# A change to a kernel

A Trainium2 kernel in raw Bass. Each change is traced through the code before it is run; then its result is given, and at the end why.

## The inputs

From the reference program:

~~~python
kernel_name = 'mk_audio_tower_d1_tok_aud1d1024_r4_da87fd'
~~~

The reference program's inputs, by name, type and shape:

~~~text
x: float32 [32, 1024]
L0_tok_W_h: float32 [512, 32]
L0_tok_b_h: float32 [512]
L0_tok_W_o: float32 [256, 512]
L0_tok_b_o: float32 [256]
L0_tok_W_r: float32 [256, 32]
L0_tok_b_r: float32 [256]
L0_attn_Wq: float32 [16, 16]
L0_attn_Wk: float32 [16, 16]
L0_attn_Wv: float32 [16, 16]
L0_attn_W_out: float32 [256, 256]
L0_attn_b_out: float32 [256]
L0_ffn_w_freq_real: float32 [256, 256]
L0_ffn_w_freq_imag: float32 [256, 256]
L0_ffn_bias: float32 [256]
~~~

## The kernel

This version passes the check below. Parts that the changes do not touch are left out, as marked.

~~~python
from contextlib import ExitStack
import concourse.bass as bass
import numpy as np
from concourse import mybir
F32 = mybir.dt.float32
BF16 = mybir.dt.bfloat16
F32R = mybir.dt.float32r
ALU = mybir.AluOpType
ACT = mybir.ActivationFunctionType
AX_X = mybir.AxisListType.X
P = 128
BATCH, LENGTH = 32, 1024
PATCH = 16
TOK = LENGTH // PATCH
TERMS = 6
TERM = PATCH + 1
STACK = TERMS * TERM
HID = 512
NC = HID // P
D = 256
HEADS, HD = 16, 16
T = BATCH * TOK // P
GROUP = 4
HALF = D // P
QUADS = 4
EPS = 1e-5
# ... lines 27 to 47 left out
FOLDED = np.concatenate([np.arange(P), [P], np.arange(D - 1, P, -1)])
def audio_tower_kernel(nc, a, out):
    with ExitStack() as ctx:
        def sb(name, shape, dtype=F32):
            return ctx.enter_context(nc.sbuf_tensor(name, shape, dtype))
        def sem(name):
            return ctx.enter_context(nc.semaphore(name))
# ... lines 55 to 76 left out
        erep = sb("erep", [HD, P])
        score_w = sb("score_w", [P, P])
        wv_blocks = sb("wv_blocks", [P, P])
        value_w = sb("value_w", [P, HALF, D])
        fr = sb("fr", [P, 2, D])
        fi = sb("fi", [P, 2, D])
        rows = sb("rows", [P, 4, D])
        cols = sb("cols", [P, 4, P])
        halfway = sb("halfway", [P, 2, D])
        halfway_stats = sb("halfway_stats", [P, 2, 6])
        halfway_mv = sb("halfway_mv", [P, 2, 2])
        mix_w = sb("mix_w", [P, HALF, D])
        bout_bc = sb("bout_bc", [P, D])
        fbias_bc = sb("fbias_bc", [P, D])
        xs = sb("xs", [P, T, PATCH])
# ... lines 92 to 97 left out
        h_all = sb("h_all", [P, T, D])
# ... lines 99 to 101 left out
        rstd1 = sb("rstd1", [P, T])
        shift1 = sb("shift1", [P, T])
        half_neg = sb("half_neg", [P, T])
        warm = sb("warm", [P, 1])
        xh = [sb(f"xh{i}", [P, D]) for i in range(2)]
        xblk = [sb(f"xblk{i}", [P, 2, D]) for i in range(2)]
        xT = sb("xT", [P, D])
        xzT = [sb(f"xzT{i}", [P, 2 * HALF, 2, TOK]) for i in range(2)]
        qT = [sb(f"qT{i}", [P, HALF, P]) for i in range(2)]
        minus_raw = sb("minus_raw", [P, HALF, P])
        minus_rows = sb("minus_rows_sb", [P, HALF, P], F32R)
# ... lines 113 to 118 left out
        inv_sum = sb("inv_sum", [P, D // 32, 2])
        inv_rows = sb("inv_rows", [P, D])
        onT = sb("onT", [P, HALF, P])
        sideT = sb("sideT", [P, D])
        hb = [sb(f"hb{i}", [P, D]) for i in range(2)]
        h2 = sb("h2", [P, D])
        h2b = [sb(f"h2b{i}", [P, D]) for i in range(2)]
        stats2 = sb("stats2", [P, 6])
# ... lines 127 to 130 left out
        bank = [ctx.enter_context(nc.psum_tensor(f"bank{i}", [P, 512], F32)) for i in range(8)]
        bank16 = [b[:].bitcast(BF16) for b in bank]
        HID_BANK, MIX_BANK = (0, 1), (6, 5)
        WO_BANK = (2, 3, 4, 5)
        VALUE_BANK, HALFWAY_BANK, MIXW_BANK = 2, 3, 5
        X_BANK, PV_BANK, MAX_BANK, PROJ_BANK = 4, 5, 6, 7
        FREQ_BANK, SIDE_BANK, QUERY_BANK = MAX_BANK, PROJ_BANK, PROJ_BANK
        b_loaded = sem("b_loaded")
        x_loaded, w_loaded, wo_loaded = sem("x_loaded"), sem("w_loaded"), sem("wo_loaded")
        ident_loaded, att_loaded, wout_loaded, freq_loaded, bias_loaded = (
# ... lines 141 to 148 left out
        wout_turned, wout_copied, value_done, value_copied = (
            sem("wout_turned"), sem("wout_copied"), sem("value_done"), sem("value_copied"))
        rows_set, cols_set = sem("rows_set"), sem("cols_set")
        halfway_done, halfway_copied, mixw_done, mixw_copied = (
            sem("halfway_done"), sem("halfway_copied"), sem("mixw_done"), sem("mixw_copied"))
# ... lines 154 to 157 left out
        h_copied, hb_done, stats1_done, mv1_done, ve1_done, rstd1_done, shift1_done = (
            sem("h_copied"), sem("hb_done"), sem("stats1_done"), sem("mv1_done"), sem("ve1_done"),
            sem("rstd1_done"), sem("shift1_done"))
        xh_set, x1_turned, xT_copied, xzT_copied = sem("xh_set"), sem("x1_turned"), sem("xT_copied"), sem("xzT_copied")
        xblk_same = sem("xblk_same")
        xblk_crossed = [sem("xblk_crossed0"), sem("xblk_crossed1")]
        q_done, q_copied = sem("q_done"), sem("q_copied")
        scores_done, max_done, max_turned, max_copied = (
            sem("scores_done"), sem("max_done"), sem("max_turned"), sem("max_copied"))
        max_hi_set, max_lo_set = sem("max_hi_set"), sem("max_lo_set")
        keyed_done, exp_done = sem("keyed_done"), sem("exp_done")
        sums_turned, inv_done, inv_spread = sem("sums_turned"), sem("inv_done"), sem("inv_spread")
        side_turned, side_copied = sem("side_turned"), sem("side_copied")
        pv_done, on_set = sem("pv_done"), sem("on_set")
        proj_done, h2_done = sem("proj_done"), sem("h2_done")
        stats2_done, mv2_done, ve2_done, rstd2_done = sem("stats2_done"), sem("mv2_done"), sem("ve2_done"), sem("rstd2_done")
        h2b_done, freq_done, y_set = sem("h2b_done"), sem("freq_done"), sem("y_set")
# ... lines 175 to 185 left out
        X_SLOTS = (slice(0, 3), slice(3, 5), slice(5, 6))
        W_SLOTS = (slice(1, 6, 2), slice(2, 5, 2), slice(0, 1))
# ... lines 188 to 235 left out
        def _(act):
# ... lines 237 to 255 left out
            def silu(t, par):
                act.wait_ge(hid_done, t + 1)
                if not first(t, 2):
                    act.wait_ge(mix_done, t - 1)
                nc.scalar.activation(hid_hi[:, par, :], bank[HID_BANK[par]][:], ACT.Silu).then_inc(hi_done, 1)
                if at(t, 0):
                    wo_leading((2, 3))
                nc.scalar.activation(hidT[:, par, :], bank[HID_BANK[par]][:], ACT.Silu).then_inc(silu_done, 1)
            def copy_h(t, par):
                act.wait_ge(mix_done, t + 1)
                nc.scalar.activation(tile_of(h_all, t), bank[MIX_BANK[par]][:, 0:D], ACT.Copy).then_inc(h_copied, 1)
# ... lines 267 to 272 left out
            for t in range(3, T - 2):
                silu(t, t % 2)
                copy_h(t - 1, (t - 1) % 2)
            def normalize(t):
                par = t % 2
                act.wait_ge(shift1_done, t // (T // 2) + 1)
                if t >= 2:
                    act.wait_ge(xblk_same, t - 1)
                    act.wait_ge(xblk_crossed[t % 2], 32 * (t // 2))
                nc.scalar.activation(xh[par][:], h_all[:, t, :], ACT.Identity,
                                     bias=shift1[:, t:t + 1], scale=rstd1[:, t:t + 1]).then_inc(xh_set, 1)
            def copy_xT(t):
                act.wait_ge(x1_turned, t + 1)
                nc.scalar.activation(xT[:], bank[X_BANK][:, 0:D], ACT.Copy).then_inc(xT_copied, 1)
            def copy_xzT(t):
                for e in range(2):
                    nc.scalar.activation(xzT[t % 2][:, :, e, :], bank[X_BANK][:, 0:D].rearrange("p (g k) -> p g k", k=TOK),
                                         ACT.Copy, scale=parity[:, e:e + 1]).then_inc(xzT_copied, 1)
            def copy_q(t):
                act.wait_ge(q_done, t + 1)
                nc.scalar.activation(qT[t % 2][:].rearrange("p a t -> p (a t)"), bank[QUERY_BANK][:, 0:D],
                                     ACT.Copy).then_inc(q_copied, 1)
            def copy_max(t):
                act.wait_ge(max_turned, t + 1)
                nc.scalar.activation(maxT[:], bank[MAX_BANK][:, 0:P], ACT.Copy).then_inc(max_copied, 1)
            def exponent(t):
                for j in range(QUADS):
                    act.wait_ge(keyed_done, QUADS * t + j + 1)
                    nc.scalar.activation(pT[:, j, :], bank[j][:, D:2 * D], ACT.Exp).then_inc(exp_done, 1)
            def copy_side(t):
                act.wait_ge(side_turned, t + 1)
                nc.scalar.activation(sideT[:], bank[SIDE_BANK][:, D:2 * D], ACT.Copy).then_inc(side_copied, 1)
            def step(i):
                if i + 3 < T:
                    normalize(i + 3)
                if i >= 1:
                    copy_side(i - 1)
                if i + 2 < T:
                    copy_xT(i + 2)
                    copy_xzT(i + 2)
                if i + 1 < T:
                    copy_max(i + 1)
                if i + 2 < T:
                    copy_q(i + 2)
                if i + 1 < T:
                    exponent(i + 1)
            silu(T - 2, 0)
            copy_xT(0)
            copy_h(T - 3, 1)
            silu(T - 1, 1)
            copy_q(0)
            copy_h(T - 2, 0)
            nc.scalar.activation(warm[:], half_neg[:, 0:1], ACT.Exp)
            copy_xT(1)
            copy_h(T - 1, 1)
            copy_max(0)
            copy_q(1)
            act.wait_ge(att_loaded, 112)
            normalize(2)
            exponent(0)
            for i in range(T):
                step(i)
            copy_side(T - 1)
        @block.gpsimd
        def _(pool):
            nc.gpsimd.memset(half_neg[:], -0.5).then_inc(const_set, 1)
            nc.gpsimd.memset(w_terms[:, :, STACK:P], 0.0).then_inc(const_set, 1)
            nc.gpsimd.memset(x_terms[:, :, STACK:P], 0.0).then_inc(const_set, 1)
            nc.gpsimd.memset(x_slots[:, :, 0:3, PATCH], 1.0).then_inc(const_set, 1)
            nc.gpsimd.memset(x_slots[:, :, 3:TERMS, PATCH], 0.0).then_inc(const_set, 1)
# ... lines 343 to 373 left out
            def inv_std1(half):
                tiles = slice(T // 2 * half, T // 2 * (half + 1))
                pool.wait_ge(ve1_done, half + 1)
                nc.gpsimd.tensor_tensor(rstd1[:, tiles], ve1[:, tiles], half_neg[:, tiles],
                                        ALU.pow).then_inc(rstd1_done, 1)
            def place_same(t):
                pool.wait_ge(xh_set, t + 1)
                if t >= 2:
                    pool.wait_ge(pv_done, t - 1)
                for b in range(2):
                    last = nc.gpsimd.tensor_scalar(
                        xblk[t % 2][:, b, :].rearrange("p (g e d) -> p g e d", e=2, d=HD)[:, :, b, :],
                        xh[t % 2][:].rearrange("p (g e d) -> p g e d", e=2, d=HD)[:, :, b, :],
                        parity[:, 2 + b:3 + b], 1.0, ALU.mult, ALU.mult)
                last.then_inc(xblk_same, 1)
            def residual_bias(t):
                if t >= 2:
                    pool.wait_ge(h2_done, t - 1)
                pool.wait_ge(h_copied, t + 1)
                nc.gpsimd.tensor_tensor(hb[t % 2][:], h_all[:, t, :], bout_bc[:], ALU.add).then_inc(hb_done, 1)
            def inv_std2(t):
                pool.wait_ge(ve2_done, t + 1)
                if t >= 2:
                    pool.wait_ge(y_set, t - 1)
                nc.gpsimd.tensor_tensor(rstd2[t % 2][:], ve2[:], half_neg[:, 0:1], ALU.pow).then_inc(rstd2_done, 1)
            def add_bias(t):
                if t >= 2:
                    pool.wait_ge(y_set, t - 1)
                pool.wait_ge(h2_done, t + 1)
                nc.gpsimd.tensor_tensor(h2b[t % 2][:], h2[:], fbias_bc[:], ALU.add).then_inc(h2b_done, 1)
            def normalize(t):
                pool.wait_ge(shift1_done, 1)
                nc.gpsimd.tensor_scalar(xh[t][:], h_all[:, t, :], rstd1[:, t:t + 1], shift1[:, t:t + 1],
                                        ALU.mult, ALU.add).then_inc(xh_set, 1)
            def step(i):
                if i >= 1:
                    add_bias(i - 1)
                if i < T:
                    residual_bias(i)
                if i + 2 < T:
                    place_same(i + 2)
                if i >= 1:
                    inv_std2(i - 1)
            inv_std1(0)
            normalize(0)
            normalize(1)
            place_same(0)
            place_same(1)
            step(0)
            inv_std1(1)
            for i in range(1, T + 1):
                step(i)
        @block.vector
        def _(dve):
# ... lines 428 to 463 left out
            def remainder(t, par):
                dve.wait_ge(silu_done, t + 1)
                nc.vector.tensor_tensor(hid_lo[:, par, :], hidT[:, par, :], hid_hi[:, par, :].bitcast(F32),
                                        ALU.subtract).then_inc(lo_done, 1)
# ... lines 468 to 484 left out
            def h_stats(t):
                dve.wait_ge(h_copied, t + 1)
                nc.vector.bn_stats(tile_of(stats1, t), tile_of(h_all, t)).then_inc(stats1_done, 1)
            def variance1(half):
                tiles = slice(T // 2 * half, T // 2 * (half + 1))
                dve.wait_ge(stats1_done, T // 2 * (half + 1))
                for t in range(T // 2 * half, T // 2 * (half + 1)):
                    nc.vector.bn_aggr(mv1[:, t, :], stats1[:, t, :]).then_inc(mv1_done, 1)
                dve.wait_ge(mv1_done, T // 2 * (half + 1))
                nc.vector.tensor_scalar(ve1[:, tiles], mv1[:, tiles, 1], EPS, None, ALU.add).then_inc(ve1_done, 1)
            def mean_shift(half):
                tiles = slice(T // 2 * half, T // 2 * (half + 1))
                dve.wait_ge(rstd1_done, half + 1)
                nc.vector.scalar_tensor_tensor(shift1[:, tiles], mv1[:, tiles, 0], -1.0, rstd1[:, tiles],
                                               ALU.mult, ALU.mult).then_inc(shift1_done, 1)
            def center_halfway(c):
# ... lines 501 to 506 left out
                nc.vector.tensor_scalar(halfway[:, c, :], half, halfway_mv[:, c, 0:1], None,
                                        ALU.subtract).then_inc(halfway_copied, 1)
            def copy_value_weights():
                dve.wait_ge(value_done, HALF)
                nc.vector.tensor_copy(value_w[:].rearrange("p c n -> p (c n)"), bank[VALUE_BANK][:]).then_inc(value_copied, 1)
            def copy_mix_weights():
                dve.wait_ge(mixw_done, HALF)
                nc.vector.tensor_scalar(mix_w[:].rearrange("p c n -> p (c n)"), bank[MIXW_BANK][:], 1.0 / D, None,
                                        ALU.mult).then_inc(mixw_copied, 1)
            def copy_xzT(t):
                dve.wait_ge(xT_copied, t + 1)
                for e in range(2):
                    nc.vector.tensor_scalar(xzT[t][:, :, e, :], bank[X_BANK][:, 0:D].rearrange("p (g k) -> p g k", k=TOK),
                                            parity[:, e:e + 1], None, ALU.mult).then_inc(xzT_copied, 1)
            remainder(2, 0)
            h_stats(0)
# ... lines 523 to 530 left out
            for t in range(T // 2 + 3, T - 2):
                remainder(t, t % 2)
                h_stats(t - 3)
            mean_shift(0)
            dve.wait_ge(att_loaded, 112)
            remainder(T - 2, 0)
            h_stats(T - 5)
            copy_xzT(0)
            remainder(T - 1, 1)
            h_stats(T - 4)
            def maximum(t, j):
                dve.wait_ge(scores_done, QUADS * t + j + 1)
                nc.vector.tensor_reduce(rowmax[:, j, :], bank[j][:, 0:D].rearrange("p (h k) -> p h k", k=TOK),
                                        AX_X, ALU.max).then_inc(max_done, 1)
            def split_max(t):
                dve.wait_ge(max_done, QUADS * (t + 1))
                if t >= 1:
                    dve.wait_ge(max_turned, t)
                nc.vector.tensor_copy(max_terms[:, :, 0:4], rowmax[:]).then_inc(max_hi_set, 1)
                dve.wait_ge(max_hi_set, t + 1)
                nc.vector.tensor_tensor(max_terms[:, :, 4:8], rowmax[:], max_terms[:, :, 0:4].bitcast(F32),
                                        ALU.subtract).then_inc(max_lo_set, 1)
            def divide(t):
# ... lines 554 to 560 left out
                                    inv_sum[:].rearrange("p c e -> p (c e)").unsqueeze(2).to_broadcast([P, D // HD, HD])
                                    ).then_inc(inv_spread, 1)
                dve.wait_ge(inv_spread, t + 1)
                nc.vector.tensor_tensor(onT[:].rearrange("p a t -> p (a t)"), bank[PV_BANK][:, 0:D],
                                        inv_rows[:], ALU.mult).then_inc(on_set, 1)
            def finish(t):
                dve.wait_ge(h2b_done, t + 1)
                dve.wait_ge(rstd2_done, t + 1)
                if t >= 2:
                    dve.wait_ge(y_stored[t % 2], 16 * (t // 2))
                dve.wait_ge(freq_done, t + 1)
                if t + 2 < T:
                    dve.wait_ge(max_copied, t + 3)
                nc.vector.scalar_tensor_tensor(y[t % 2][:], bank[FREQ_BANK][:, D:2 * D], rstd2[t % 2][:], h2b[t % 2][:],
                                               ALU.mult, ALU.add).then_inc(y_set, 1)
            def residual(t):
                if t >= 1:
                    dve.wait_ge(h2b_done, t)
                dve.wait_ge(hb_done, t + 1)
                dve.wait_ge(proj_done, t + 1)
                nc.vector.tensor_tensor(h2[:], bank[PROJ_BANK][:, 0:D], hb[t % 2][:], ALU.add).then_inc(h2_done, 1)
            def variance2(t):
                dve.wait_ge(h2_done, t + 1)
                nc.vector.bn_stats(stats2[:], h2[:]).then_inc(stats2_done, 1)
                dve.wait_ge(stats2_done, t + 1)
                nc.vector.bn_aggr(mv2[:], stats2[:]).then_inc(mv2_done, 1)
                dve.wait_ge(mv2_done, t + 1)
                if t >= 1:
                    dve.wait_ge(rstd2_done, t)
                nc.vector.tensor_scalar(ve2[:], mv2[:, 1:2], EPS, None, ALU.add).then_inc(ve2_done, 1)
            def step(i):
                if i >= 1:
                    residual(i - 1)
                if i + 1 < T:
                    for j in range(QUADS):
                        maximum(i + 1, j)
                    split_max(i + 1)
                if i < T:
                    divide(i)
                if i >= 1:
                    variance2(i - 1)
                    finish(i - 1)
            dve.wait_ge(const_set, 8)
            for j in range(QUADS):
                maximum(0, j)
            split_max(0)
            copy_xzT(1)
            h_stats(T - 3)
            h_stats(T - 2)
            copy_mix_weights()
            step(0)
            h_stats(T - 1)
            variance1(1)
            step(1)
            mean_shift(1)
            for i in range(2, T + 1):
                step(i)
        @block.tensor
        def _(pe):
# ... lines 620 to 642 left out
            def hidden(t, par):
                if not first(t, 2):
                    pe.wait_ge(silu_done, t - 1)
                for c in range(NC):
                    last = pe.matmul(bank[HID_BANK[par]][:, c * P:(c + 1) * P], w_termsT[:, c * P:(c + 1) * P],
                                     x_termsT[:, bass.ds(t * P, P)], start=True, stop=True)
                last.then_inc(hid_done, 1)
            def mix(t, par):
                pe.wait_ge(hi_done, t + 1)
                if not first(t, 2):
                    pe.wait_ge(h_copied, t - 1)
                for w in (wo_hi, wo_lo):
                    if at(t, 0):
                        pe.wait_ge(wo_copied if w is wo_hi else wo_split, NC)
                    for c in range(NC):
                        pe.matmul(bank[MIX_BANK[par]][:, 0:D], hid_hi[:, par, c * P:(c + 1) * P], w[:, c, :],
                                  start=(c == 0 and w is wo_hi), stop=False)
                pe.wait_ge(lo_done, t + 1)
                for c in range(NC):
                    pe.matmul(bank[MIX_BANK[par]][:, 0:D], hid_lo[:, par, c * P:(c + 1) * P], wo_hi[:, c, :],
                              start=False, stop=False)
                pe.matmul(bank[MIX_BANK[par]][:, 0:D], x_termsT[:, bass.ds(t * P, P)], wr_termsT[:],
                          start=False, stop=True).then_inc(mix_done, 1)
# ... lines 666 to 688 left out
            def scores(t):
                pe.wait_ge(xzT_copied, 2 * (t + 1))
                pe.wait_ge(q_copied, t + 1)
                for pair in ((0, 1), (2, 3)):
                    for half in range(HALF):
                        for j in pair:
                            if half == 0 and t >= 1:
                                pe.wait_ge(exp_done, QUADS * (t - 1) + j + 1)
                            rows32 = slice(32 * j, 32 * j + 32)
                            for b in range(2):
                                last = pe.matmul(bank[j][TOK * b:TOK * b + TOK, half * P:(half + 1) * P],
                                                 qT[t % 2][rows32, half, TOK * b:TOK * b + TOK],
                                                 xzT[t % 2][rows32, 2 * half + b, :, :].rearrange("p e k -> p (e k)"),
                                                 start=True, stop=True)
                            if half == HALF - 1:
                                last.then_inc(scores_done, 1)
            def keyed_scores(t):
                for half in range(HALF):
                    for b in range(2):
                        for j in range(QUADS):
                            if half == 0 and b == 0:
                                pe.wait_ge(max_done, QUADS * t + j + 1)
                            rows32 = slice(32 * j, 32 * j + 32)
                            at0 = D + half * P + TOK * b
                            pe.matmul(bank[j][:, at0:at0 + TOK],
                                      xzT[t % 2][rows32, 2 * half + b, :, :].rearrange("p e k -> p (e k)"),
                                      qT[t % 2][rows32, half, TOK * b:TOK * b + TOK],
                                      start=(half == 0 and b == 0), stop=False, skip_group_check=True)
            def take_max(t):
                pe.wait_ge(max_copied, t + 1)
                if t == 0:
                    pe.wait_ge(minus_set, 1)
                for half in range(HALF):
                    for j in range(QUADS):
                        rows32 = slice(32 * j, 32 * j + 32)
                        last = pe.matmul(bank[j][:, D + half * P:D + (half + 1) * P], minus_rows[rows32, half, :],
                                         maxT[rows32, :], start=False, stop=(half == HALF - 1), skip_group_check=True)
                        if half == HALF - 1:
                            last.then_inc(keyed_done, 1)
            def turn_max(t):
                pe.wait_ge(max_lo_set, t + 1)
                if t == 0:
                    pe.wait_ge(h_copied, T - 1)
                pe.transpose(bank[MAX_BANK][:, 0:P], max_terms[:].rearrange("p j r -> p (j r)").bitcast(F32),
                             ident[:]).then_inc(max_turned, 1)
            def turn_side(t):
                pe.wait_ge(h2_done, t + 1)
                for half in range(HALF):
                    last = pe.transpose(bank[SIDE_BANK][:, D + half * P:D + (half + 1) * P],
                                        h2[:, half * P:(half + 1) * P], ident[:])
                last.then_inc(side_turned, 1)
            def weigh(t):
                pe.wait_ge(exp_done, QUADS * (t + 1))
                pe.wait_ge(xblk_same, t + 1)
                pe.wait_ge(xblk_crossed[t % 2], 32 * (t // 2 + 1))
                if t == 0:
                    pe.wait_ge(mixw_copied, 1)
                if t >= 1:
                    pe.wait_ge(on_set, t)
                for j in range(QUADS):
                    pe.matmul(bank[PV_BANK][32 * j:32 * j + 32, D:2 * D], pair_ones[:], pT[:, j, :], start=True, stop=True)
                for half in range(HALF):
                    for b in range(2):
                        cols = slice(half * P + TOK * b, half * P + TOK * (b + 1))
                        for j in range(QUADS):
                            last = pe.matmul(bank[PV_BANK][32 * j:32 * j + 32, cols],
                                             xblk[t % 2][:, b, half * P + 32 * j:half * P + 32 * j + 32],
                                             pT[:, j, cols], start=True, stop=True)
                last.then_inc(pv_done, 1)
            def mix_freq(t):
                pe.wait_ge(side_copied, t + 1)
                if t >= 1:
                    pe.wait_ge(y_set, t)
                for half in range(HALF):
                    last = pe.matmul(bank[FREQ_BANK][:, D:2 * D], sideT[:, half * P:(half + 1) * P], mix_w[:, half, :],
                                     start=(half == 0), stop=(half == HALF - 1))
                last.then_inc(freq_done, 1)
            def project(t):
                pe.wait_ge(on_set, t + 1)
                pe.wait_ge(q_copied, min(t + 3, T))
                for half in range(HALF):
                    last = pe.matmul(bank[PROJ_BANK][:, 0:D], onT[:, half, :], value_w[:, half, :],
                                     start=(half == 0), stop=(half == HALF - 1))
                last.then_inc(proj_done, 1)
            def turn_x(t):
                pe.wait_ge(xh_set, t + 1)
                for half in range(HALF):
                    last = pe.transpose(bank[X_BANK][:, half * P:(half + 1) * P], xh[t % 2][:, half * P:(half + 1) * P],
                                        ident[:])
                last.then_inc(x1_turned, 1)
            def query(t):
                pe.wait_ge(xT_copied, t + 1)
                pe.matmul(bank[QUERY_BANK][:, 0:D], score_w[:], xT[:], start=True, stop=True).then_inc(q_done, 1)
            def value_weights():
                pe.wait_ge(small_copied, 2)
                for c in range(HALF):
# ... lines 785 to 791 left out
            def cols_spectrum(c):
                pe.wait_ge(halfway_copied, 2)
                half = bank[MIXW_BANK][:, c * D:(c + 1) * D]
                pe.matmul(half, halfway[:, 0, c * P:(c + 1) * P], cosine[:], start=True, stop=False)
                pe.matmul(half, halfway[:, 1, c * P:(c + 1) * P], sine[:], start=False, stop=True).then_inc(mixw_done, 1)
            def step(i):
                if i + 1 < T:
                    scores(i + 1)
                if i >= 1:
                    turn_side(i - 1)
                weigh(i)
                if i + 2 < T:
                    turn_x(i + 2)
                if i >= 1:
                    mix_freq(i - 1)
                if i + 1 < T:
                    turn_max(i + 1)
                if i + 2 < T:
                    query(i + 2)
                if i + 1 < T:
                    keyed_scores(i + 1)
                    take_max(i + 1)
                project(i)
            for t in range(2, T - 3):
                hidden(t + 1, (t + 1) % 2)
                mix(t, t % 2)
# ... lines 818 to 824 left out
            mix(T - 3, 1)
            query(0)
            hidden(T - 1, 1)
            mix(T - 2, 0)
            pe.wait_ge(silu_done, T)
            pe.wait_ge(value_copied, 1)
            pe.wait_ge(halfway_copied, 2)
            scores(0)
            turn_x(1)
            mix(T - 1, 1)
            query(1)
            turn_max(0)
            pe.wait_ge(h_copied, T)
            for c in range(HALF):
                cols_spectrum(c)
            keyed_scores(0)
            take_max(0)
            for i in range(T):
                step(i)
            turn_side(T - 1)
            mix_freq(T - 1)
_INS = {
    "x": "x", "L0_tok_W_h": "W_h", "L0_tok_b_h": "b_h", "L0_tok_W_o": "W_o", "L0_tok_b_o": "b_o",
    "L0_tok_W_r": "W_r", "L0_tok_b_r": "b_r", "L0_attn_Wq": "Wq", "L0_attn_Wk": "Wk", "L0_attn_Wv": "Wv",
# ... lines 849 to 851 left out
def kernel(**inputs):
# ... lines 853 to 860 left out
    for short, v in data.items():
        v = np.ascontiguousarray(v)
        arrays[f"in_{short}"] = v
        args[short] = nc.dram_tensor(f"in_{short}", v.shape, mybir.dt.from_np(v.dtype), kind="ExternalInput").ap()
    out = nc.dram_tensor("out_0", (BATCH, TOK, D), F32, kind="ExternalOutput").ap()
# ... lines 866 to 869 left out
~~~

## The check

Each version is built for the chip and then run in the instruction-level simulator with its race detector on. The run must end, and the outputs must be finite and agree with the reference within bounds. A version can fail by a data race, a semaphore race, a deadlock, NaN or inf, wrong values, a read of memory that it has not written, or a refusal by the build. The simulator fills memory that was never written with NaN and refuses most reads of bytes that still belong to an earlier tile. The race detector takes semaphore waits and drains, with what follows from them, as order. Queue order serves between TensorE's matmuls and transposes, except in the row-tile case below; on another engine it does not order a compute instruction's write after an earlier compute instruction's read, whatever the distance. It also counts as data races, when nothing orders them, two engines on one PSUM bank and 32-partition quadrant, reads included; two matmuls from different row tiles of one tiling mode into one bank and quadrant; and two Pool instructions in which different Q7 cores both read or both write the same 16 partitions, the cores being counted from each operand's start partition. A wait on an engine's compute instruction covers its earlier compute instructions. Most reads of SBUF or PSUM bytes last written under another tensor's name are refused, padding included.

## Change 1, to the kernel above

~~~diff
--- before.py
+++ after.py
@@ -77,7 +77,8 @@
         erep = sb("erep", [HD, P])
         score_w = sb("score_w", [P, P])
         wv_blocks = sb("wv_blocks", [P, P])
-        value_w = sb("value_w", [P, HALF, D])
+        value_hi = sb("value_hi", [P, HALF, D], F32R)
+        value_lo = sb("value_lo", [P, HALF, D], F32R)
         fr = sb("fr", [P, 2, D])
         fi = sb("fi", [P, 2, D])
         rows = sb("rows", [P, 4, D])
@@ -85,7 +86,8 @@
         halfway = sb("halfway", [P, 2, D])
         halfway_stats = sb("halfway_stats", [P, 2, 6])
         halfway_mv = sb("halfway_mv", [P, 2, 2])
-        mix_w = sb("mix_w", [P, HALF, D])
+        mix_hi = sb("mix_hi", [P, HALF, D], F32R)
+        mix_lo = sb("mix_lo", [P, HALF, D], F32R)
         bout_bc = sb("bout_bc", [P, D])
         fbias_bc = sb("fbias_bc", [P, D])
         xs = sb("xs", [P, T, PATCH])
@@ -106,7 +108,7 @@
         xh = [sb(f"xh{i}", [P, D]) for i in range(2)]
         xblk = [sb(f"xblk{i}", [P, 2, D]) for i in range(2)]
         xT = sb("xT", [P, D])
-        xzT = [sb(f"xzT{i}", [P, 2 * HALF, 2, TOK]) for i in range(2)]
+        xzT = [sb(f"xzT{i}", [P, 2 * HALF, 2, TOK]) for i in range(3)]
         qT = [sb(f"qT{i}", [P, HALF, P]) for i in range(2)]
         minus_raw = sb("minus_raw", [P, HALF, P])
         minus_rows = sb("minus_rows_sb", [P, HALF, P], F32R)
@@ -119,8 +121,12 @@
         inv_sum = sb("inv_sum", [P, D // 32, 2])
         inv_rows = sb("inv_rows", [P, D])
         onT = sb("onT", [P, HALF, P])
+        on_hi = sb("on_hi", [P, HALF, P], F32R)
+        on_lo = sb("on_lo", [P, HALF, P], F32R)
         sideT = sb("sideT", [P, D])
-        hb = [sb(f"hb{i}", [P, D]) for i in range(2)]
+        side_hi = sb("side_hi", [P, D], F32R)
+        side_lo = sb("side_lo", [P, D], F32R)
+        hb_all = sb("hb_all", [P, T, D])
         h2 = sb("h2", [P, D])
         h2b = [sb(f"h2b{i}", [P, D]) for i in range(2)]
         stats2 = sb("stats2", [P, 6])
@@ -132,9 +138,9 @@
         bank16 = [b[:].bitcast(BF16) for b in bank]
         HID_BANK, MIX_BANK = (0, 1), (6, 5)
         WO_BANK = (2, 3, 4, 5)
-        VALUE_BANK, HALFWAY_BANK, MIXW_BANK = 2, 3, 5
+        VALUE_BANK, HALFWAY_BANK, MIXW_BANK = 2, 3, 7
         X_BANK, PV_BANK, MAX_BANK, PROJ_BANK = 4, 5, 6, 7
-        FREQ_BANK, SIDE_BANK, QUERY_BANK = MAX_BANK, PROJ_BANK, PROJ_BANK
+        FREQ_BANK, SIDE_BANK, QUERY_BANK = MAX_BANK, PROJ_BANK, X_BANK
         b_loaded = sem("b_loaded")
         x_loaded, w_loaded, wo_loaded = sem("x_loaded"), sem("w_loaded"), sem("wo_loaded")
         ident_loaded, att_loaded, wout_loaded, freq_loaded, bias_loaded = (
@@ -168,6 +174,9 @@
         keyed_done, exp_done = sem("keyed_done"), sem("exp_done")
         sums_turned, inv_done, inv_spread = sem("sums_turned"), sem("inv_done"), sem("inv_spread")
         side_turned, side_copied = sem("side_turned"), sem("side_copied")
+        side_hi_set, side_lo_set = sem("side_hi_set"), sem("side_lo_set")
+        on_hi_set, on_lo_set = sem("on_hi_set"), sem("on_lo_set")
+        value_led, mix_led = sem("value_led"), sem("mix_led")
         pv_done, on_set = sem("pv_done"), sem("on_set")
         proj_done, h2_done = sem("proj_done"), sem("h2_done")
         stats2_done, mv2_done, ve2_done, rstd2_done = sem("stats2_done"), sem("mv2_done"), sem("ve2_done"), sem("rstd2_done")
@@ -273,24 +282,16 @@
             for t in range(3, T - 2):
                 silu(t, t % 2)
                 copy_h(t - 1, (t - 1) % 2)
-            def normalize(t):
-                par = t % 2
-                act.wait_ge(shift1_done, t // (T // 2) + 1)
-                if t >= 2:
-                    act.wait_ge(xblk_same, t - 1)
-                    act.wait_ge(xblk_crossed[t % 2], 32 * (t // 2))
-                nc.scalar.activation(xh[par][:], h_all[:, t, :], ACT.Identity,
-                                     bias=shift1[:, t:t + 1], scale=rstd1[:, t:t + 1]).then_inc(xh_set, 1)
             def copy_xT(t):
                 act.wait_ge(x1_turned, t + 1)
                 nc.scalar.activation(xT[:], bank[X_BANK][:, 0:D], ACT.Copy).then_inc(xT_copied, 1)
             def copy_xzT(t):
                 for e in range(2):
-                    nc.scalar.activation(xzT[t % 2][:, :, e, :], bank[X_BANK][:, 0:D].rearrange("p (g k) -> p g k", k=TOK),
+                    nc.scalar.activation(xzT[t % 3][:, :, e, :], bank[X_BANK][:, 0:D].rearrange("p (g k) -> p g k", k=TOK),
                                          ACT.Copy, scale=parity[:, e:e + 1]).then_inc(xzT_copied, 1)
             def copy_q(t):
                 act.wait_ge(q_done, t + 1)
-                nc.scalar.activation(qT[t % 2][:].rearrange("p a t -> p (a t)"), bank[QUERY_BANK][:, 0:D],
+                nc.scalar.activation(qT[t % 2][:].rearrange("p a t -> p (a t)"), bank[QUERY_BANK][:, D:2 * D],
                                      ACT.Copy).then_inc(q_copied, 1)
             def copy_max(t):
                 act.wait_ge(max_turned, t + 1)
@@ -301,38 +302,45 @@
                     nc.scalar.activation(pT[:, j, :], bank[j][:, D:2 * D], ACT.Exp).then_inc(exp_done, 1)
             def copy_side(t):
                 act.wait_ge(side_turned, t + 1)
+                nc.scalar.activation(side_hi[:], bank[SIDE_BANK][:, D:2 * D], ACT.Copy).then_inc(side_hi_set, 1)
+                if t >= 1:
+                    act.wait_ge(side_lo_set, t)
                 nc.scalar.activation(sideT[:], bank[SIDE_BANK][:, D:2 * D], ACT.Copy).then_inc(side_copied, 1)
+            def lead_on(t):
+                act.wait_ge(on_set, t + 1)
+                nc.scalar.activation(on_hi[:], onT[:], ACT.Copy).then_inc(on_hi_set, 1)
             def step(i):
-                if i + 3 < T:
-                    normalize(i + 3)
                 if i >= 1:
                     copy_side(i - 1)
-                if i + 2 < T:
-                    copy_xT(i + 2)
-                    copy_xzT(i + 2)
-                if i + 1 < T:
+                if i + 3 < T:
+                    copy_xT(i + 3)
+                    copy_xzT(i + 3)
+                if 0 <= i + 1 < T:
                     copy_max(i + 1)
-                if i + 2 < T:
-                    copy_q(i + 2)
-                if i + 1 < T:
+                if i < T:
+                    lead_on(i)
+                if 0 <= i + 1 < T:
                     exponent(i + 1)
+                if i + 3 < T:
+                    copy_q(i + 3)
             silu(T - 2, 0)
             copy_xT(0)
             copy_h(T - 3, 1)
+            copy_q(0)
             silu(T - 1, 1)
-            copy_q(0)
+            copy_xT(1)
             copy_h(T - 2, 0)
+            copy_q(1)
             nc.scalar.activation(warm[:], half_neg[:, 0:1], ACT.Exp)
-            copy_xT(1)
+            act.wait_ge(att_loaded, 112)
+            copy_xT(2)
+            copy_xzT(2)
             copy_h(T - 1, 1)
             copy_max(0)
-            copy_q(1)
-            act.wait_ge(att_loaded, 112)
-            normalize(2)
+            copy_q(2)
             exponent(0)
-            for i in range(T):
+            for i in range(T + 1):
                 step(i)
-            copy_side(T - 1)
         @block.gpsimd
         def _(pool):
             nc.gpsimd.memset(half_neg[:], -0.5).then_inc(const_set, 1)
@@ -387,10 +395,8 @@
                         parity[:, 2 + b:3 + b], 1.0, ALU.mult, ALU.mult)
                 last.then_inc(xblk_same, 1)
             def residual_bias(t):
-                if t >= 2:
-                    pool.wait_ge(h2_done, t - 1)
                 pool.wait_ge(h_copied, t + 1)
-                nc.gpsimd.tensor_tensor(hb[t % 2][:], h_all[:, t, :], bout_bc[:], ALU.add).then_inc(hb_done, 1)
+                nc.gpsimd.tensor_tensor(hb_all[:, t, :], h_all[:, t, :], bout_bc[:], ALU.add).then_inc(hb_done, 1)
             def inv_std2(t):
                 pool.wait_ge(ve2_done, t + 1)
                 if t >= 2:
@@ -402,23 +408,49 @@
                 pool.wait_ge(h2_done, t + 1)
                 nc.gpsimd.tensor_tensor(h2b[t % 2][:], h2[:], fbias_bc[:], ALU.add).then_inc(h2b_done, 1)
             def normalize(t):
-                pool.wait_ge(shift1_done, 1)
-                nc.gpsimd.tensor_scalar(xh[t][:], h_all[:, t, :], rstd1[:, t:t + 1], shift1[:, t:t + 1],
+                pool.wait_ge(shift1_done, t // (T // 2) + 1)
+                if t >= 2:
+                    pool.wait_ge(x1_turned, t - 1)
+                    pool.wait_ge(xblk_same, t - 1)
+                    pool.wait_ge(xblk_crossed[t % 2], 32 * (t // 2))
+                nc.gpsimd.tensor_scalar(xh[t % 2][:], h_all[:, t, :], rstd1[:, t:t + 1], shift1[:, t:t + 1],
                                         ALU.mult, ALU.add).then_inc(xh_set, 1)
+            def split_side(t):
+                pool.wait_ge(side_copied, t + 1)
+                if t >= 1:
+                    pool.wait_ge(freq_done, t)
+                nc.gpsimd.tensor_tensor(side_lo[:], sideT[:], side_hi[:].bitcast(F32), ALU.subtract).then_inc(side_lo_set, 1)
+            def split_on(t):
+                pool.wait_ge(on_hi_set, t + 1)
+                if t >= 1:
+                    pool.wait_ge(proj_done, t)
+                nc.gpsimd.tensor_tensor(on_lo[:], onT[:], on_hi[:].bitcast(F32), ALU.subtract).then_inc(on_lo_set, 1)
             def step(i):
                 if i >= 1:
-                    add_bias(i - 1)
-                if i < T:
-                    residual_bias(i)
+                    split_side(i - 1)
                 if i + 2 < T:
                     place_same(i + 2)
+                if i < T:
+                    split_on(i)
                 if i >= 1:
+                    add_bias(i - 1)
                     inv_std2(i - 1)
+                if EARLY + i < T:
+                    residual_bias(EARLY + i)
+                if i + 4 < T:
+                    normalize(i + 4)
+            EARLY = T // 2 + 2
+            for t in range(T // 2):
+                residual_bias(t)
             inv_std1(0)
+            for t in range(T // 2, EARLY):
+                residual_bias(t)
             normalize(0)
             normalize(1)
             place_same(0)
             place_same(1)
+            normalize(2)
+            normalize(3)
             step(0)
             inv_std1(1)
             for i in range(1, T + 1):
@@ -508,11 +540,19 @@
                                         ALU.subtract).then_inc(halfway_copied, 1)
             def copy_value_weights():
                 dve.wait_ge(value_done, HALF)
-                nc.vector.tensor_copy(value_w[:].rearrange("p c n -> p (c n)"), bank[VALUE_BANK][:]).then_inc(value_copied, 1)
+                nc.vector.tensor_copy(value_hi[:].rearrange("p c n -> p (c n)"), bank[VALUE_BANK][:]).then_inc(value_led, 1)
+                dve.wait_ge(value_led, 1)
+                nc.vector.tensor_tensor(value_lo[:].rearrange("p c n -> p (c n)"), bank[VALUE_BANK][:],
+                                        value_hi[:].rearrange("p c n -> p (c n)").bitcast(F32),
+                                        ALU.subtract).then_inc(value_copied, 1)
             def copy_mix_weights():
                 dve.wait_ge(mixw_done, HALF)
-                nc.vector.tensor_scalar(mix_w[:].rearrange("p c n -> p (c n)"), bank[MIXW_BANK][:], 1.0 / D, None,
-                                        ALU.mult).then_inc(mixw_copied, 1)
+                nc.vector.tensor_scalar(mix_hi[:].rearrange("p c n -> p (c n)"), bank[MIXW_BANK][:], 1.0 / D, None,
+                                        ALU.mult).then_inc(mix_led, 1)
+                dve.wait_ge(mix_led, 1)
+                nc.vector.scalar_tensor_tensor(mix_lo[:].rearrange("p c n -> p (c n)"), bank[MIXW_BANK][:], 1.0 / D,
+                                               mix_hi[:].rearrange("p c n -> p (c n)").bitcast(F32),
+                                               ALU.mult, ALU.subtract).then_inc(mixw_copied, 1)
             def copy_xzT(t):
                 dve.wait_ge(xT_copied, t + 1)
                 for e in range(2):
@@ -531,7 +571,8 @@
             for t in range(T // 2 + 3, T - 2):
                 remainder(t, t % 2)
                 h_stats(t - 3)
-            mean_shift(0)
+                if t == T // 2 + 4:
+                    mean_shift(0)
             dve.wait_ge(att_loaded, 112)
             remainder(T - 2, 0)
             h_stats(T - 5)
@@ -540,6 +581,8 @@
             h_stats(T - 4)
             def maximum(t, j):
                 dve.wait_ge(scores_done, QUADS * t + j + 1)
+                if t >= 1:
+                    dve.wait_ge(exp_done, QUADS * (t - 1) + j + 1)
                 nc.vector.tensor_reduce(rowmax[:, j, :], bank[j][:, 0:D].rearrange("p (h k) -> p h k", k=TOK),
                                         AX_X, ALU.max).then_inc(max_done, 1)
             def split_max(t):
@@ -561,6 +604,8 @@
                                     inv_sum[:].rearrange("p c e -> p (c e)").unsqueeze(2).to_broadcast([P, D // HD, HD])
                                     ).then_inc(inv_spread, 1)
                 dve.wait_ge(inv_spread, t + 1)
+                if t >= 1:
+                    dve.wait_ge(on_lo_set, t)
                 nc.vector.tensor_tensor(onT[:].rearrange("p a t -> p (a t)"), bank[PV_BANK][:, 0:D],
                                         inv_rows[:], ALU.mult).then_inc(on_set, 1)
             def finish(t):
@@ -569,8 +614,6 @@
                 if t >= 2:
                     dve.wait_ge(y_stored[t % 2], 16 * (t // 2))
                 dve.wait_ge(freq_done, t + 1)
-                if t + 2 < T:
-                    dve.wait_ge(max_copied, t + 3)
                 nc.vector.scalar_tensor_tensor(y[t % 2][:], bank[FREQ_BANK][:, D:2 * D], rstd2[t % 2][:], h2b[t % 2][:],
                                                ALU.mult, ALU.add).then_inc(y_set, 1)
             def residual(t):
@@ -578,7 +621,7 @@
                     dve.wait_ge(h2b_done, t)
                 dve.wait_ge(hb_done, t + 1)
                 dve.wait_ge(proj_done, t + 1)
-                nc.vector.tensor_tensor(h2[:], bank[PROJ_BANK][:, 0:D], hb[t % 2][:], ALU.add).then_inc(h2_done, 1)
+                nc.vector.tensor_tensor(h2[:], bank[PROJ_BANK][:, 0:D], hb_all[:, t, :], ALU.add).then_inc(h2_done, 1)
             def variance2(t):
                 dve.wait_ge(h2_done, t + 1)
                 nc.vector.bn_stats(stats2[:], h2[:]).then_inc(stats2_done, 1)
@@ -589,28 +632,33 @@
                     dve.wait_ge(rstd2_done, t)
                 nc.vector.tensor_scalar(ve2[:], mv2[:, 1:2], EPS, None, ALU.add).then_inc(ve2_done, 1)
             def step(i):
-                if i >= 1:
-                    residual(i - 1)
-                if i + 1 < T:
-                    for j in range(QUADS):
-                        maximum(i + 1, j)
-                    split_max(i + 1)
                 if i < T:
                     divide(i)
                 if i >= 1:
                     variance2(i - 1)
+                if i + 2 < T:
+                    for j in range(QUADS):
+                        maximum(i + 2, j)
+                if i < T:
+                    residual(i)
+                if i + 2 < T:
+                    split_max(i + 2)
+                if i >= 1:
                     finish(i - 1)
             dve.wait_ge(const_set, 8)
+            copy_xzT(1)
             for j in range(QUADS):
                 maximum(0, j)
             split_max(0)
-            copy_xzT(1)
             h_stats(T - 3)
             h_stats(T - 2)
+            h_stats(T - 1)
             copy_mix_weights()
+            for j in range(QUADS):
+                maximum(1, j)
+            split_max(1)
+            variance1(1)
             step(0)
-            h_stats(T - 1)
-            variance1(1)
             step(1)
             mean_shift(1)
             for i in range(2, T + 1):
@@ -693,12 +741,14 @@
                     for half in range(HALF):
                         for j in pair:
                             if half == 0 and t >= 1:
-                                pe.wait_ge(exp_done, QUADS * (t - 1) + j + 1)
+                                pe.wait_ge(max_done, QUADS * (t - 1) + j + 1)
+                            if half == 0 and t >= 2:
+                                pe.wait_ge(exp_done, QUADS * (t - 2) + j + 1)
                             rows32 = slice(32 * j, 32 * j + 32)
                             for b in range(2):
                                 last = pe.matmul(bank[j][TOK * b:TOK * b + TOK, half * P:(half + 1) * P],
                                                  qT[t % 2][rows32, half, TOK * b:TOK * b + TOK],
-                                                 xzT[t % 2][rows32, 2 * half + b, :, :].rearrange("p e k -> p (e k)"),
+                                                 xzT[t % 3][rows32, 2 * half + b, :, :].rearrange("p e k -> p (e k)"),
                                                  start=True, stop=True)
                             if half == HALF - 1:
                                 last.then_inc(scores_done, 1)
@@ -711,7 +761,7 @@
                             rows32 = slice(32 * j, 32 * j + 32)
                             at0 = D + half * P + TOK * b
                             pe.matmul(bank[j][:, at0:at0 + TOK],
-                                      xzT[t % 2][rows32, 2 * half + b, :, :].rearrange("p e k -> p (e k)"),
+                                      xzT[t % 3][rows32, 2 * half + b, :, :].rearrange("p e k -> p (e k)"),
                                       qT[t % 2][rows32, half, TOK * b:TOK * b + TOK],
                                       start=(half == 0 and b == 0), stop=False, skip_group_check=True)
             def take_max(t):
@@ -729,6 +779,8 @@
                 pe.wait_ge(max_lo_set, t + 1)
                 if t == 0:
                     pe.wait_ge(h_copied, T - 1)
+                if t >= 3:
+                    pe.wait_ge(y_set, t - 2)
                 pe.transpose(bank[MAX_BANK][:, 0:P], max_terms[:].rearrange("p j r -> p (j r)").bitcast(F32),
                              ident[:]).then_inc(max_turned, 1)
             def turn_side(t):
@@ -742,7 +794,7 @@
                 pe.wait_ge(xblk_same, t + 1)
                 pe.wait_ge(xblk_crossed[t % 2], 32 * (t // 2 + 1))
                 if t == 0:
-                    pe.wait_ge(mixw_copied, 1)
+                    pe.wait_ge(h_copied, T)
                 if t >= 1:
                     pe.wait_ge(on_set, t)
                 for j in range(QUADS):
@@ -760,25 +812,41 @@
                 if t >= 1:
                     pe.wait_ge(y_set, t)
                 for half in range(HALF):
-                    last = pe.matmul(bank[FREQ_BANK][:, D:2 * D], sideT[:, half * P:(half + 1) * P], mix_w[:, half, :],
-                                     start=(half == 0), stop=(half == HALF - 1))
+                    for w in (mix_hi, mix_lo):
+                        pe.matmul(bank[FREQ_BANK][:, D:2 * D], side_hi[:, half * P:(half + 1) * P], w[:, half, :],
+                                  start=(half == 0 and w is mix_hi), stop=False)
+                pe.wait_ge(side_lo_set, t + 1)
+                for half in range(HALF):
+                    last = pe.matmul(bank[FREQ_BANK][:, D:2 * D], side_lo[:, half * P:(half + 1) * P], mix_hi[:, half, :],
+                                     start=False, stop=(half == HALF - 1))
                 last.then_inc(freq_done, 1)
             def project(t):
-                pe.wait_ge(on_set, t + 1)
-                pe.wait_ge(q_copied, min(t + 3, T))
+                pe.wait_ge(on_hi_set, t + 1)
+                if t == 0:
+                    pe.wait_ge(mixw_copied, 1)
+                if t >= 1:
+                    pe.wait_ge(side_copied, t)
                 for half in range(HALF):
-                    last = pe.matmul(bank[PROJ_BANK][:, 0:D], onT[:, half, :], value_w[:, half, :],
-                                     start=(half == 0), stop=(half == HALF - 1))
+                    for w in (value_hi, value_lo):
+                        pe.matmul(bank[PROJ_BANK][:, 0:D], on_hi[:, half, :], w[:, half, :],
+                                  start=(half == 0 and w is value_hi), stop=False)
+                pe.wait_ge(on_lo_set, t + 1)
+                for half in range(HALF):
+                    last = pe.matmul(bank[PROJ_BANK][:, 0:D], on_lo[:, half, :], value_hi[:, half, :],
+                                     start=False, stop=(half == HALF - 1))
                 last.then_inc(proj_done, 1)
             def turn_x(t):
                 pe.wait_ge(xh_set, t + 1)
+                if t >= 1:
+                    pe.wait_ge(q_copied, t)
                 for half in range(HALF):
                     last = pe.transpose(bank[X_BANK][:, half * P:(half + 1) * P], xh[t % 2][:, half * P:(half + 1) * P],
                                         ident[:])
                 last.then_inc(x1_turned, 1)
             def query(t):
                 pe.wait_ge(xT_copied, t + 1)
-                pe.matmul(bank[QUERY_BANK][:, 0:D], score_w[:], xT[:], start=True, stop=True).then_inc(q_done, 1)
+                pe.wait_ge(xzT_copied, 2 * (t + 1))
+                pe.matmul(bank[QUERY_BANK][:, D:2 * D], score_w[:], xT[:], start=True, stop=True).then_inc(q_done, 1)
             def value_weights():
                 pe.wait_ge(small_copied, 2)
                 for c in range(HALF):
@@ -795,23 +863,27 @@
                 pe.matmul(half, halfway[:, 0, c * P:(c + 1) * P], cosine[:], start=True, stop=False)
                 pe.matmul(half, halfway[:, 1, c * P:(c + 1) * P], sine[:], start=False, stop=True).then_inc(mixw_done, 1)
             def step(i):
-                if i + 1 < T:
-                    scores(i + 1)
-                if i >= 1:
-                    turn_side(i - 1)
-                weigh(i)
-                if i + 2 < T:
-                    turn_x(i + 2)
+                if 0 <= i + 3 < T:
+                    turn_x(i + 3)
+                if 0 <= i + 2 < T:
+                    scores(i + 2)
+                if 0 <= i + 1 < T:
+                    turn_max(i + 1)
+                    keyed_scores(i + 1)
+                    take_max(i + 1)
                 if i >= 1:
                     mix_freq(i - 1)
-                if i + 1 < T:
-                    turn_max(i + 1)
-                if i + 2 < T:
-                    query(i + 2)
-                if i + 1 < T:
-                    keyed_scores(i + 1)
-                    take_max(i + 1)
-                project(i)
+                if 0 <= i < T:
+                    project(i)
+                if 0 <= i + 3 < T:
+                    query(i + 3)
+                if i == -1:
+                    for c in range(HALF):
+                        cols_spectrum(c)
+                if 0 <= i + 1 < T:
+                    weigh(i + 1)
+                if 0 <= i < T:
+                    turn_side(i)
             for t in range(2, T - 3):
                 hidden(t + 1, (t + 1) % 2)
                 mix(t, t % 2)
@@ -825,24 +897,16 @@
             mix(T - 3, 1)
             query(0)
             hidden(T - 1, 1)
+            turn_x(1)
             mix(T - 2, 0)
+            query(1)
             pe.wait_ge(silu_done, T)
             pe.wait_ge(value_copied, 1)
             pe.wait_ge(halfway_copied, 2)
             scores(0)
-            turn_x(1)
             mix(T - 1, 1)
-            query(1)
-            turn_max(0)
-            pe.wait_ge(h_copied, T)
-            for c in range(HALF):
-                cols_spectrum(c)
-            keyed_scores(0)
-            take_max(0)
-            for i in range(T):
+            for i in range(-1, T + 1):
                 step(i)
-            turn_side(T - 1)
-            mix_freq(T - 1)
 _INS = {
     "x": "x", "L0_tok_W_h": "W_h", "L0_tok_b_h": "b_h", "L0_tok_W_o": "W_o", "L0_tok_b_o": "b_o",
     "L0_tok_W_r": "W_r", "L0_tok_b_r": "b_r", "L0_attn_Wq": "Wq", "L0_attn_Wk": "Wk", "L0_attn_Wv": "Wv",
~~~

### Trace

1. Hunks in order.
- `value_w`, `mix_w` become F32R pairs `value_hi/lo`, `mix_hi/lo`. `xzT` gets 3 slots.
- `on_hi/lo`, `side_hi/lo` and `hb_all` are new; `hb` goes.
- `MIXW_BANK` moves 5→7; `QUERY_BANK` moves to bank 4, columns D:2D.
- Six semaphores are added.
- ACT loses `normalize`, gains `lead_on`, and `copy_side` writes two buffers; its order is one tile earlier.
- Pool gets every `normalize`, plus `split_side` and `split_on`; `residual_bias` loses its `h2_done` wait.
- DVE: weight splits, early `mean_shift(0)`, new waits in `maximum` and `divide`, `finish` loses `max_copied`, step reordered.
- PE: waits in `scores`, `turn_max`, `weigh`, `project`, `turn_x` and `query`, three-product matmuls, steps from -1 to T.

2. Can bank 4 collide, now that it holds X and query? T is 16. `query(t)` waits `xT_copied` t+1 and `xzT_copied` 2(t+1), so all readers of columns 0:D are done. `turn_x(t)` waits `q_copied` t, so `query(t-1)` has been read. `turn_x(2)` needs `q_copied` 2, which ACT issues before `copy_xT(2)`. The chain also covers `xT`, whose reader is `query(t-1)`.

3. `xzT_copied` has two incrementing engines: DVE for tiles 0 and 1, ACT from 2. ACT's first comes after `x1_turned` 3, which follows `query(1)`, which waited for 4. The counts cannot mix.

4. Slots. `copy_xzT(t)` overwrites slot t%3, last read by `keyed_scores(t-3)` in PE step t-4; ACT waits on `turn_x(t)` in step t-3. `copy_q(t)` overwrites `qT[t%2]`, read by `keyed_scores(t-2)` in step t-3; `query(t)` comes later in that step. Both are covered by a wait on a later PE instruction.

5. Banks 0-3: `scores(i+2)` now precedes the exponent of tile i+1. It waits `max_done` for tile i+1 and `exp_done` for tile i, so no other engine reads bank j. Then `keyed_scores(i+1)` and `take_max(i+1)` write and ACT reads bank j. Can DVE's `maximum(i+2,j)` meet them? `dve.wait_ge(exp_done, QUADS * (t - 1) + j + 1)` holds it until the exponent of tile i+1 on that bank is done. The Trainium skill's PSUM page says a `first_mm` clears bits, not data, so the scores in 0:D survive the start of the keyed group. No `scores` comes between that start and `take_max`. Row tile j goes to bank j only.

6. `rowmax`: `maximum` rewrites what `split_max` read on the same queue. At start-up `mix_led` is waited between `split_max(0)` and `maximum(1)`; in the loop `divide` waits `inv_spread` between. `max_terms` is guarded by `max_turned`, and `maxT` by `turn_max(t)` lying after `take_max(t-1)`.

7. Bank 6: `finish` lost its `max_copied` wait. `mix_freq(i-1)` now follows `take_max(i+1)`, which waited `max_copied` i+2, so `freq_done` carries that order. The next `turn_max(i+2)` waits `y_set` i, meaning `finish(i-1)`; for t=3 that is `y_set` 1. Closed. At t=0 `h_copied` 15 covers tile 14 in that bank.

8. Bank 7: `cols_spectrum` runs in step -1, DVE reads it, and `project(0)` waits `mixw_copied`. `project(t)` waits `side_copied` t, which follows both ACT reads. `turn_side(t)` waits `h2_done`. Bank 5: `weigh(0)` waits `h_copied` T, later ones wait `on_set`.

9. Does `copy_side(t)` overwrite `side_hi` while Pool's `split_side(t-1)` reads it? The write comes before `act.wait_ge(side_lo_set, t)`. But `side_turned` t+1 follows `mix_freq(t-1)`, and that waited `side_lo_set` t. Its own PE reads are covered too. `side_lo` is guarded by `freq_done`, `sideT` by `side_lo_set`.

10. `on_hi`: `lead_on(t)` waits `on_set` t+1. `divide(t)` is behind `on_lo_set` t and `weigh(t)`, the latter issued after `project(t-1)`. Parts of `divide` are left out, but its printed `on_lo_set` wait already closes `split_on(t-1)`, and `weigh(t)`'s place after `project(t-1)` closes the rest through the sums it must divide. `on_lo` waits `proj_done`.

11. `h2`: `residual(i)` writes it after PE's `turn_side(i-1)`, covered by `proj_done` i+1; after `add_bias`, by `h2b_done`; after `bn_stats`, by `stats2_done`. `mv2` and `inv_rows` are reused across waits in `split_max` or `finish`. `hb_all` has a slot per tile, so the dropped wait protected nothing now.

12. `xh`: `normalize(t)` waits `x1_turned` t-1, `xblk_same` t-1 and `xblk_crossed` 32*(t//2), so all three readers of tile t-2 are done. `xh_set` now has one engine.

13. Deadlock, start-up. PE: `query(0)`, `hidden(15)`, `turn_x(1)`, `mix(14)`, `query(1)`, `scores(0)`, `mix(15)`, step -1. ACT gives `copy_q(0)` after `copy_h(13)`, and `mix(13)` precedes both. DVE reaches `copy_xzT(0)` after `remainder(14)`, needing `silu(14)`. DVE's `copy_mix_weights` waits on `cols_spectrum`; before it PE needs `max_lo_set` 1, `max_copied` 1 and `xzT_copied` 6, none needing later DVE work. `mean_shift(0)` at t=12 needs Pool with `h_copied` 8 and `ve1_done` 1 only.

14. Deadlock, middle i. `turn_x(i+3)` needs Pool step i-1, whose `split_on(i-1)` needs `lead_on(i-1)` and whose `inv_std2(i-2)` needs `variance2(i-2)` in DVE step i-1. `maximum(i+2)` needs `exponent(i+1)`, which needs `take_max(i+1)` and `divide(i)`, both earlier. `turn_max(i+1)` needs `split_max(i+1)` and `finish(i-2)`, both in DVE step i-1. `place_crossed` and `store` are unseen; the passing ACT `normalize(i+3)` already required the crossing of i+1 ahead of the copy that gates store i-1, and the new order requires the same pair. No cycle.

15. Last trips: PE step 16 gives `mix_freq(15)`, ACT `copy_side(15)`, Pool `add_bias(15)`, DVE `finish(15)`. `normalize(8)` at Pool step 4 needs `mean_shift(1)`, after DVE step 1; `inv_std1(1)` comes after Pool step 0. `EARLY` is 10 and tiles 10 to 15 follow in steps 0 to 5.

16. Operands: F32R meets F32R in each new product; the low parts subtract the bitcast leading part, with one PSUM input per DVE instruction. Pool touches SBUF only. Three products keep near-fp32 values. SBUF grows by 24 KiB a partition (14 of it `hb_all`); the total cannot be formed. The wait for the `bout_bc` load lies in left-out Pool lines.

17. Weighing: no place leads to a fault. The riskiest access is `copy_side`'s early write of `side_hi`, closed by `pe.wait_ge(side_lo_set, t + 1)` ahead of `turn_side`. Remaining doubt is unseen space and the bias load. The version is expected to pass.

Verdict before the run: it passes the check (chance of passing: 82 in 100).

### Result

The version passed the check. It also gave the right result on a Trainium2 chip.

## Why change 1 passed

A near version failed with a data race:

~~~text
PsumBankConflict: PSUM bank conflict (core 0): PE WRITE(bank6) and the earlier DVE READ(bank6) both use PSUM bank 6, partitions 0-31, and nothing orders them: the earlier instruction is DVE instruction #316 and engine PE is only synchronized with DVE instructions through #315.
[cut]
~~~

From that version to this one:

~~~diff
--- before.py
+++ after.py
@@ -810,4 +810,6 @@
             def mix_freq(t):
                 pe.wait_ge(side_copied, t + 1)
+                if t >= 1:
+                    pe.wait_ge(y_set, t)
                 for half in range(HALF):
                     for w in (mix_hi, mix_lo):
~~~

The easiest break is in bank 6: `mix_freq(t)` overwrites columns `D:2 * D`, which DVE's `finish(t-1)` reads for `y`. `side_copied` does not order the two. It goes back through `turn_side(t)` to `h2_done`, that is `residual(t)`, and DVE's `step` issues `residual(i)` before `finish(i - 1)`. The line that closes it is `pe.wait_ge(y_set, t)`, kept from the earlier kernel.

In middle steps `turn_max(i+1)` waits `y_set` i-1, the same value, just before `mix_freq(i-1)`. That help stops at i = 15, since there is no `turn_max(16)`. `mix_freq(14)` needs `y_set` 14, while `turn_max(15)` gave only 13; `mix_freq(15)` is exposed in the same way.

The near version lacks just this wait. Its message has PE writing bank 6 against a DVE read, with PE synchronised one DVE instruction short. In DVE step 14 no `maximum` or `split_max` remains, so `residual(14)` and `finish(13)` are neighbours. They are likely #315 and #316, though the message does not name them.

The deciding rule, from the stated check and the Trainium skill's PSUM page, is that two engines on one bank and quadrant need an order. This version also ran correctly on the chip; no chip run of the near version is shown.

The trace in hindsight. The forecast was right. Step 7 came nearest: it ordered `max_copied` before `finish` and `y_set` before `turn_max`. It left out the pair the near version broke, `finish(t-1)` reading while `mix_freq(t)` writes, and never quoted that function's own `y_set` wait. Step 17 instead called `side_hi` the riskiest access; step 9's order for it does hold. Recounted: growth 24 KiB, `EARLY` 10, `mean_shift(0)` at t = 12, `xzT_copied` 6 for `query(2)`.

Step 10 rested partly on the left-out part of `divide`, step 14 on `place_crossed` and `store`, step 16 on the `bout_bc` load and the space total. The pass settles these for this version.

To carry over. When steps are reordered so that a bank's writer follows another tile's wait, check the last trips too: a neighbour such as `turn_max` that carries the same semaphore value may stop being issued there, leaving only the writer's own wait against the earlier read.
